# Phase C: where the layer-norm mean and variance are kept, and where the Vector engine's statistics steps sit in its turn

A Trainium2 kernel in raw Bass, reviewed for correctness before it was run.

## The reference

~~~python
import numpy as np
import jax
import jax.numpy as jnp
def _softmax(x, axis=-1):
    return jax.nn.softmax(x, axis=axis)
def _gelu(x):
    return jax.nn.gelu(x, approximate=True)
def _silu(x):
    return jax.nn.silu(x)
def _sigmoid(x):
    return jax.nn.sigmoid(x)
def _layernorm(x, axis=-1, eps=1e-05):
    m = jnp.mean(x, axis=axis, keepdims=True)
    v = jnp.var(x, axis=axis, keepdims=True)
    return (x - m) / jnp.sqrt(v + eps)
def _scatter_add(tgt, idx, src, axis=0):
    return tgt.at[idx].add(src)
def _segment_sum(src, seg, n):
    return jax.ops.segment_sum(src, seg, n)
kernel_name = 'mk_vit_tower_cls_d2_tok_img512_r4_858d69'
def setup_inputs(seed: int=0):
    np.random.seed(seed)
    _w = jnp.asarray
    def _rec_inputs():
        import jax
        import jax.numpy as jnp
        _rk = jax.random.key(seed)
        x = -0.000153849 + 1.00027 * jax.random.normal(jax.random.fold_in(_rk, 1), (4, 3, 224, 224), jnp.float32)
        cls_tok = 0.02 * jax.random.normal(jax.random.fold_in(_rk, 5), (1, 1, 128), jnp.float32)
        return (x, cls_tok)
    x, cls_tok = _rec_inputs()
    def _L0_tok_setup():
        import jax, jax.numpy as jnp
        import numpy as np
        PATCH = 4
        EMBED = 128
        BATCH = 32
        key = jax.random.key(seed)
        k1, k2, k3 = jax.random.split(key, 3)
        x = jax.random.normal(k1, (BATCH, 3, 64, 64), dtype=jnp.float32)
        W = jax.random.normal(k2, (EMBED, PATCH * PATCH * 3), dtype=jnp.float32) * 0.02
        b = jnp.zeros((EMBED,), dtype=jnp.float32)
        cls = jax.random.normal(k3, (1, 1, EMBED), dtype=jnp.float32)
        return {'x': x, 'W': W, 'b': b, 'cls': cls}
    _L0_tok_all = _L0_tok_setup()
    _L0_tok_in = {k: v for k, v in _L0_tok_all.items() if k in ('W', 'b', 'cls')}
    del _L0_tok_all
    def _L0_attn_setup():
        import jax, jax.numpy as jnp
        import numpy as np
        B, T, D_MODEL = (2, 256, 128)
        EXPAND = 2
        D_INNER = D_MODEL * EXPAND
        STATE = 16
        K_CONV = 4
        def _silu(v):
            return v * jax.nn.sigmoid(v)
        key = jax.random.key(seed)
        ks = jax.random.split(key, 10)
        sc = lambda k, shape: jax.random.normal(k, shape, jnp.float32) * 0.02
        return {'x': jax.random.normal(ks[0], (B, T, D_MODEL), jnp.float32), 'ln_g': jnp.ones((D_MODEL,), jnp.float32), 'ln_b': jnp.zeros((D_MODEL,), jnp.float32), 'W_in': sc(ks[1], (2 * D_INNER, D_MODEL)), 'conv_w': sc(ks[2], (D_INNER, 1, K_CONV)), 'conv_b': jnp.zeros((D_INNER,), jnp.float32), 'W_B': sc(ks[3], (STATE, D_INNER)), 'W_C': sc(ks[4], (STATE, D_INNER)), 'W_dt': sc(ks[5], (D_INNER, D_INNER)), 'b_dt': jax.random.uniform(ks[6], (D_INNER,), jnp.float32, -4.0, -1.0), 'log_A': jnp.broadcast_to(jnp.log(jnp.arange(1, STATE + 1, dtype=jnp.float32)), (D_INNER, STATE)), 'W_out': sc(ks[7], (D_MODEL, D_INNER))}
    _L0_attn_all = _L0_attn_setup()
    _L0_attn_in = {k: v for k, v in _L0_attn_all.items() if k in ('ln_g', 'ln_b', 'W_in', 'conv_w', 'conv_b', 'W_B', 'W_C', 'W_dt', 'b_dt', 'log_A', 'W_out')}
    del _L0_attn_all
    def _L0_ffn_setup():
        import jax, jax.numpy as jnp
        import numpy as np
        B, T, D = (4, 2048, 128)
        E, F, CAP = (8, 512, 1024)
        key = jax.random.key(seed)
        ks = jax.random.split(key, 6)
        s = 0.02
        return {'x': jax.random.normal(ks[0], (B, T, D), dtype=jnp.float32), 'Wr': jax.random.normal(ks[1], (D, E), dtype=jnp.float32) * s, 'W1': jax.random.normal(ks[2], (E, D, F), dtype=jnp.float32) * s, 'b1': jax.random.normal(ks[3], (E, F), dtype=jnp.float32) * s, 'W2': jax.random.normal(ks[4], (E, F, D), dtype=jnp.float32) * s, 'b2': jax.random.normal(ks[5], (E, D), dtype=jnp.float32) * s}
    _L0_ffn_all = _L0_ffn_setup()
    _L0_ffn_in = {k: v for k, v in _L0_ffn_all.items() if k in ('Wr', 'W1', 'b1', 'W2', 'b2')}
    del _L0_ffn_all
    def _L1_attn_setup():
        import jax, jax.numpy as jnp
        import numpy as np
        H = 8
        W = 64
        SHIFT = True
        DIM = 128
        SCALE = (DIM // H) ** (-0.5)
        key = jax.random.key(seed)
        k1, k2, k3, k4 = jax.random.split(key, 4)
        x = jax.random.normal(k1, (8, 1024, DIM), dtype=jnp.float32)
        w_qkv = jax.random.normal(k2, (3 * DIM, DIM), dtype=jnp.float32) * 0.02
        w_proj = jax.random.normal(k3, (DIM, DIM), dtype=jnp.float32) * 0.02
        b_proj = jax.random.normal(k4, (DIM,), dtype=jnp.float32) * 0.02
        return {'x': x, 'w_qkv': w_qkv, 'w_proj': w_proj, 'b_proj': b_proj}
    _L1_attn_all = _L1_attn_setup()
    _L1_attn_in = {k: v for k, v in _L1_attn_all.items() if k in ('w_qkv', 'w_proj', 'b_proj')}
    del _L1_attn_all
    def _L1_ffn_setup():
        import jax, jax.numpy as jnp
        import numpy as np
        B, T, C = (8, 256, 128)
        H = 256
        G, EG = (2, 4)
        E = G * EG
        K = 2
        LN_EPS = 1e-05
        def _swiglu(x):
            a, b = jnp.split(x, 2, axis=-1)
            return jax.nn.silu(a) * b
        key = jax.random.key(seed)
        ks = jax.random.split(key, 8)
        n = lambda k, shape, s: jax.random.normal(k, shape, dtype=jnp.float32) * s
        return {'x': n(ks[0], (B, T, C), 1.0), 'ln_scale': jnp.ones((C,), jnp.float32), 'ln_bias': jnp.zeros((C,), jnp.float32), 'shared_in_w': n(ks[1], (2 * H, C), 0.02), 'shared_out_w': n(ks[2], (C, H), 0.02), 'shared_out_b': jnp.zeros((C,), jnp.float32), 'expert_in_w': n(ks[3], (2 * H, C), 0.02), 'expert_out_weight': n(ks[4], (E, C, H), 0.02), 'expert_out_bias': jnp.zeros((E, C), jnp.float32), 'group_gate_w': n(ks[5], (G, C), 0.02), 'expert_gate_w': n(ks[6], (E, C), 0.02), 'group_bias': jnp.zeros((G,), jnp.float32), 'expert_bias': jnp.zeros((E,), jnp.float32)}
    _L1_ffn_all = _L1_ffn_setup()
    _L1_ffn_in = {k: v for k, v in _L1_ffn_all.items() if k in ('ln_scale', 'ln_bias', 'shared_in_w', 'shared_out_w', 'shared_out_b', 'expert_in_w', 'expert_out_weight', 'expert_out_bias', 'group_gate_w', 'expert_gate_w', 'group_bias', 'expert_bias')}
    del _L1_ffn_all
    return {'x': x, 'cls_tok': cls_tok, 'L0_tok_W': _L0_tok_in['W'], 'L0_tok_b': _L0_tok_in['b'], 'L0_tok_cls': _L0_tok_in['cls'], 'L0_attn_ln_g': _L0_attn_in['ln_g'], 'L0_attn_ln_b': _L0_attn_in['ln_b'], 'L0_attn_W_in': _L0_attn_in['W_in'], 'L0_attn_conv_w': _L0_attn_in['conv_w'], 'L0_attn_conv_b': _L0_attn_in['conv_b'], 'L0_attn_W_B': _L0_attn_in['W_B'], 'L0_attn_W_C': _L0_attn_in['W_C'], 'L0_attn_W_dt': _L0_attn_in['W_dt'], 'L0_attn_b_dt': _L0_attn_in['b_dt'], 'L0_attn_log_A': _L0_attn_in['log_A'], 'L0_attn_W_out': _L0_attn_in['W_out'], 'L0_ffn_Wr': _L0_ffn_in['Wr'], 'L0_ffn_W1': _L0_ffn_in['W1'], 'L0_ffn_b1': _L0_ffn_in['b1'], 'L0_ffn_W2': _L0_ffn_in['W2'], 'L0_ffn_b2': _L0_ffn_in['b2'], 'L1_attn_w_qkv': _L1_attn_in['w_qkv'], 'L1_attn_w_proj': _L1_attn_in['w_proj'], 'L1_attn_b_proj': _L1_attn_in['b_proj'], 'L1_ffn_ln_scale': _L1_ffn_in['ln_scale'], 'L1_ffn_ln_bias': _L1_ffn_in['ln_bias'], 'L1_ffn_shared_in_w': _L1_ffn_in['shared_in_w'], 'L1_ffn_shared_out_w': _L1_ffn_in['shared_out_w'], 'L1_ffn_shared_out_b': _L1_ffn_in['shared_out_b'], 'L1_ffn_expert_in_w': _L1_ffn_in['expert_in_w'], 'L1_ffn_expert_out_weight': _L1_ffn_in['expert_out_weight'], 'L1_ffn_expert_out_bias': _L1_ffn_in['expert_out_bias'], 'L1_ffn_group_gate_w': _L1_ffn_in['group_gate_w'], 'L1_ffn_expert_gate_w': _L1_ffn_in['expert_gate_w'], 'L1_ffn_group_bias': _L1_ffn_in['group_bias'], 'L1_ffn_expert_bias': _L1_ffn_in['expert_bias']}
def reference(x, cls_tok, L0_tok_W, L0_tok_b, L0_tok_cls, L0_attn_ln_g, L0_attn_ln_b, L0_attn_W_in, L0_attn_conv_w, L0_attn_conv_b, L0_attn_W_B, L0_attn_W_C, L0_attn_W_dt, L0_attn_b_dt, L0_attn_log_A, L0_attn_W_out, L0_ffn_Wr, L0_ffn_W1, L0_ffn_b1, L0_ffn_W2, L0_ffn_b2, L1_attn_w_qkv, L1_attn_w_proj, L1_attn_b_proj, L1_ffn_ln_scale, L1_ffn_ln_bias, L1_ffn_shared_in_w, L1_ffn_shared_out_w, L1_ffn_shared_out_b, L1_ffn_expert_in_w, L1_ffn_expert_out_weight, L1_ffn_expert_out_bias, L1_ffn_group_gate_w, L1_ffn_expert_gate_w, L1_ffn_group_bias, L1_ffn_expert_bias):
    import jax
    import jax.numpy as jnp
    def _L0_tok_ref(x, W, b, cls):
        import jax, jax.numpy as jnp
        import numpy as np
        PATCH = 4
        EMBED = 128
        BATCH = 32
        B, C, H, Wd = x.shape
        p = PATCH
        nh, nw = (H // p, Wd // p)
        patches = x.reshape(B, C, nh, p, nw, p)
        patches = patches.transpose(0, 2, 4, 1, 3, 5)
        patches = patches.reshape(B, nh * nw, C * p * p)
        proj = jnp.einsum('bld,ed->ble', patches, W) + b
        cls_tok = jnp.broadcast_to(cls, (B, 1, EMBED))
        return jnp.concatenate([cls_tok, proj], axis=1)
    def _L0_attn_ref(x, ln_g, ln_b, W_in, conv_w, conv_b, W_B, W_C, W_dt, b_dt, log_A, W_out):
        import jax, jax.numpy as jnp
        import numpy as np
        B, T, D_MODEL = (2, 256, 128)
        EXPAND = 2
        D_INNER = D_MODEL * EXPAND
        STATE = 16
        K_CONV = 4
        def _silu(v):
            return v * jax.nn.sigmoid(v)
        residual = x
        mu = x.mean(-1, keepdims=True)
        var = x.var(-1, keepdims=True)
        xn = (x - mu) * jax.lax.rsqrt(var + 1e-05) * ln_g + ln_b
        xz = xn @ W_in.T
        x_main, z = jnp.split(xz, 2, axis=-1)
        xc = jnp.transpose(x_main, (0, 2, 1))
        xc = jax.lax.conv_general_dilated(xc, conv_w, window_strides=(1,), padding=[(K_CONV - 1, 0)], dimension_numbers=('NCH', 'OIH', 'NCH'), feature_group_count=D_INNER) + conv_b[None, :, None]
        x_main = _silu(jnp.transpose(xc, (0, 2, 1)))
        xf = x_main.astype(jnp.float32)
        Bt = xf @ W_B.T
        Ct = xf @ W_C.T
        dt = jax.nn.softplus(xf @ W_dt.T + b_dt)
        A = -jnp.exp(log_A)
        dA = jnp.exp(A[None, None] * dt[..., None])
        dBx = dt[..., None] * Bt[:, :, None, :] * xf[..., None]
        def comb(c1, c2):
            a1, b1 = c1
            a2, b2 = c2
            return (a1 * a2, a2 * b1 + b2)
        _, h = jax.lax.associative_scan(comb, (dA, dBx), axis=1)
        y = (h * Ct[:, :, None, :]).sum(-1).astype(x.dtype)
        out = y * _silu(z) @ W_out.T
        return residual + out
    def _L0_ffn_ref(x, Wr, W1, b1, W2, b2):
        import jax, jax.numpy as jnp
        import numpy as np
        B, T, D = (4, 2048, 128)
        E, F, CAP = (8, 512, 1024)
        Bb, Tt, Dd = x.shape
        N = Bb * Tt
        C = min(CAP, N)
        x_flat = x.reshape(N, Dd)
        logits = x_flat @ Wr
        probs = jax.nn.softmax(logits, axis=0)
        vals, idx = jax.lax.top_k(probs.T, C)
        selected = x_flat[idx]
        h = jax.nn.gelu(jnp.einsum('ecd,edf->ecf', selected, W1) + b1[:, None, :], approximate=False)
        out_e = jnp.einsum('ecf,efd->ecd', h, W2) + b2[:, None, :]
        weighted = vals[..., None] * out_e
        output = jnp.zeros_like(x_flat).at[idx.reshape(-1)].add(weighted.reshape(-1, Dd))
        return output.reshape(Bb, Tt, Dd)
    def _L1_attn_ref(x, w_qkv, w_proj, b_proj):
        import jax, jax.numpy as jnp
        import numpy as np
        H = 8
        W = 64
        SHIFT = True
        DIM = 128
        SCALE = (DIM // H) ** (-0.5)
        B, N, C = x.shape
        if SHIFT:
            x = jnp.roll(x, -W // 2, axis=1)
        pad = (W - N % W) % W
        if pad:
            x = jnp.pad(x, ((0, 0), (0, pad), (0, 0)))
        nw = x.shape[1] // W
        xw = x.reshape(B * nw, W, C)
        qkv = xw @ w_qkv.T
        qkv = qkv.reshape(B * nw, W, 3, H, C // H)
        q, k, v = (qkv[:, :, 0], qkv[:, :, 1], qkv[:, :, 2])
        attn = jnp.einsum('bwhd,bwgd->bwhg', q, k) * SCALE
        attn = jax.nn.softmax(attn, axis=-1)
        out = jnp.einsum('bwhg,bwgd->bwhd', attn, v)
        out = out.transpose(0, 2, 1, 3).reshape(B * nw, W, C)
        out = out @ w_proj.T + b_proj
        out = out.reshape(B, nw * W, C)[:, :N]
        if SHIFT:
            out = jnp.roll(out, W // 2, axis=1)
        return out
    def _L1_ffn_ref(x, ln_scale, ln_bias, shared_in_w, shared_out_w, shared_out_b, expert_in_w, expert_out_weight, expert_out_bias, group_gate_w, expert_gate_w, group_bias, expert_bias):
        import jax, jax.numpy as jnp
        import numpy as np
        B, T, C = (8, 256, 128)
        H = 256
        G, EG = (2, 4)
        E = G * EG
        K = 2
        LN_EPS = 1e-05
        def _swiglu(x):
            a, b = jnp.split(x, 2, axis=-1)
            return jax.nn.silu(a) * b
        Bx, Tx, Cx = x.shape
        S = Bx * Tx
        flat = x.reshape(S, Cx)
        mu = flat.mean(-1, keepdims=True)
        var = ((flat - mu) ** 2).mean(-1, keepdims=True)
        flat = (flat - mu) * jax.lax.rsqrt(var + LN_EPS) * ln_scale + ln_bias
        h_shared = _swiglu(flat @ shared_in_w.T)
        out_shared = h_shared @ shared_out_w.T + shared_out_b
        g_logits = flat @ group_gate_w.T + group_bias
        g_idx = jnp.argmax(g_logits, axis=-1)
        e_logits = (flat @ expert_gate_w.T).reshape(S, G, EG)
        e_sel = jnp.take_along_axis(e_logits, g_idx[:, None, None], axis=1)[:, 0, :]
        e_sel = e_sel + expert_bias.reshape(G, EG)[g_idx]
        e_probs = jax.nn.softmax(e_sel, axis=-1)
        topv, topi = jax.lax.top_k(e_probs, K)
        topv = topv / (topv.sum(-1, keepdims=True) + 1e-08)
        disp = g_idx[:, None] * EG + topi
        h_expert = _swiglu(flat @ expert_in_w.T)
        rows = jnp.arange(S)[:, None]
        comb = jnp.zeros((S, E), flat.dtype).at[rows, disp].add(topv)
        cnt = jnp.zeros((S, E), flat.dtype).at[rows, disp].add(1.0)
        routed = cnt @ expert_out_bias
        for e in range(E):
            routed = routed + comb[:, e:e + 1] * (h_expert @ expert_out_weight[e].T)
        return (out_shared + routed).reshape(Bx, Tx, Cx)
    h = _L0_tok_ref(x, L0_tok_W, L0_tok_b, L0_tok_cls)
    h = jnp.concatenate([jnp.broadcast_to(cls_tok, (h.shape[0], 1, h.shape[2])), h], axis=1)
    h = h + _L0_attn_ref(_layernorm(h, axis=-1), L0_attn_ln_g, L0_attn_ln_b, L0_attn_W_in, L0_attn_conv_w, L0_attn_conv_b, L0_attn_W_B, L0_attn_W_C, L0_attn_W_dt, L0_attn_b_dt, L0_attn_log_A, L0_attn_W_out)
    h = h + _L0_ffn_ref(_layernorm(h, axis=-1), L0_ffn_Wr, L0_ffn_W1, L0_ffn_b1, L0_ffn_W2, L0_ffn_b2)
    h = h + _L1_attn_ref(_layernorm(h, axis=-1), L1_attn_w_qkv, L1_attn_w_proj, L1_attn_b_proj)
    h = h + _L1_ffn_ref(_layernorm(h, axis=-1), L1_ffn_ln_scale, L1_ffn_ln_bias, L1_ffn_shared_in_w, L1_ffn_shared_out_w, L1_ffn_shared_out_b, L1_ffn_expert_in_w, L1_ffn_expert_out_weight, L1_ffn_expert_out_bias, L1_ffn_group_gate_w, L1_ffn_expert_gate_w, L1_ffn_group_bias, L1_ffn_expert_bias)
    return h
_drawn_inputs = setup_inputs
def setup_inputs(seed=0):
    import zlib
    import numpy as np
    out = dict(_drawn_inputs(seed))
    spreads = {'L0_tok_b': (0.0, 0.1),
     'L0_attn_ln_g': (1.0, 0.6),
     'L0_attn_ln_b': (0.0, 0.8),
     'L0_attn_conv_b': (0.0, 0.8),
     'L1_ffn_ln_scale': (1.0, 0.2),
     'L1_ffn_ln_bias': (0.0, 0.1),
     'L1_ffn_shared_out_b': (0.0, 0.8),
     'L1_ffn_expert_out_bias': (0.0, 0.628),
     'L1_ffn_group_bias': (0.0, 0.1),
     'L1_ffn_expert_bias': (0.0, 0.1)}
    factors = {'cls_tok': 48.238,
     'L0_attn_W_in': 8.0,
     'L0_attn_conv_w': 8.0,
     'L0_attn_W_B': 8.0,
     'L0_attn_W_C': 8.0,
     'L0_attn_W_dt': 8.0,
     'L0_attn_b_dt': 8.0,
     'L0_attn_log_A': 8.0,
     'L0_attn_W_out': 8.0,
     'L0_ffn_Wr': 64.0,
     'L0_ffn_W1': 64.0,
     'L0_ffn_b1': 64.0,
     'L0_ffn_W2': 64.0,
     'L0_ffn_b2': 200.0,
     'L1_ffn_shared_in_w': 7.672,
     'L1_ffn_shared_out_w': 7.713,
     'L1_ffn_expert_in_w': 8.0,
     'L1_ffn_expert_out_weight': 8.0,
     'L0_tok_cls': 17.52}
    for name, (base, spread) in spreads.items():
        noise = np.random.default_rng([zlib.crc32(name.encode()), seed]).standard_normal(out[name].shape)
        drawn = base * np.exp(spread * noise) if base else spread * noise
        out[name] = jnp.asarray(drawn.astype(out[name].dtype))
    for name, factor in factors.items():
        out[name] = (out[name] * factor).astype(out[name].dtype)
    return out
~~~

## The kernel before

This version failed with a data race:

~~~text
PsumBankConflict: PSUM bank conflict (core 0): DVE WRITE(c_p_R) and the earlier Activation READ(c_p_R) both use PSUM bank 1, partitions 0-31, and nothing orders them: the earlier instruction is Activation instruction #1786 and engine DVE is only synchronized with Activation instructions through #1785. Two engines may not access one 2048-byte PSUM bank within the same 32-partition quadrant at the same time, reads included and whether or not their bytes overlap (here partitions 0-127 on Activation and 0-127 on DVE): the bank is one single-ported RAM per partition and the hardware does not arbitrate. On trn2 the NEFF runs to completion and NRT reports TRAINIUM_NC_ERROR_TYPE_PSUM_COLLISION (NRT_EXEC_COMPLETED_WITH_ERR, code 1004), a colliding read can return corrupted data and a colliding Activation or DVE write is mostly dropped; measured for every pairing of a PE write, an Activation read or write and a DVE read or write in one block, clean across quadrants and across banks. Order the two with a semaphore wait, or put them on different banks. (neuron-cc's scheduler fences such pairs, in a pass concourse does not run; Tile serializes the accesses to each PSUM bank.)
Prior Instruction I-14636 : ACT Activation wait:S[c_route]>=8 out=[dt.float32@c_eexp_set:[[16, 128], [1, 16]]] in=[dt.float32@c_p_R_set+92:[[512, 128], [1, 16]], 0, 1, 0] func=ActivationFunctionType.Exp  update:S[c_gexp]++1
[cut]
~~~

Parts that the change does not touch are left out, as marked.

~~~python
from contextlib import ExitStack
import numpy as np
import concourse.bass as bass
from concourse import mybir
from concourse.alu_op_type import AluOpType as ALU
F32 = mybir.dt.float32
BF16 = mybir.dt.bfloat16
I32 = mybir.dt.int32
U32 = mybir.dt.uint32
ACT = mybir.ActivationFunctionType
AX = mybir.AxisListType
ds = bass.ds
P = 128
BATCH = 4
D = 128
DI = 256
NS = 16
KC = 4
PV = 48
NPATCH = 3136
T = NPATCH + 2
NTOK = BATCH * T
W = 448
W0 = W + 2
NCH = NPATCH // W
NTURN = BATCH * NCH
TT = 112
NT = W // TT
SHIFT = 32
RPI = 3200
RB = RPI
ROWS = BATCH * RB + SHIFT
EPS = 1e-5
E0 = 8
CAP = 1024
FF = 512
SPAN = 785
NLG = 16 * SPAN
# ... lines 39 to 42 left out
WORK_ORDER = (("tok", 0, "pre"), ("cen", 1, "pre"), ("var", 0, "pre"), ("out", 0, "post"), ("xm0", 1, "pre"),
# ... lines 44 to 67 left out
def build(nc, a, out, upto="C", debug=None):
    debug = debug or {}
    with ExitStack() as ctx:
        def sb(name, shape, dt=F32):
            return ctx.enter_context(nc.sbuf_tensor(name, shape, dt))
        def ps(name, shape, dt=F32):
            return ctx.enter_context(nc.psum_tensor(name, shape, dt))
        def sem(name):
            return ctx.enter_context(nc.semaphore(name))
        def dram(name, shape, dt=F32):
            return debug[name] if name in debug else nc.dram_tensor(name, shape, dt, kind="Internal").ap()
# ... lines 79 to 125 left out
def phase_a(nc, ctx, mem, a, h_rows, n_rows, logits, progs):
    def sb(name, shape, dt=F32):
        return mem.enter_context(nc.sbuf_tensor("a_" + name, shape, dt))
    def ps(name, shape, dt=F32):
        return mem.enter_context(nc.psum_tensor("a_" + name, shape, dt))
    def sem(name):
        return ctx.enter_context(nc.semaphore("a_" + name))
    DA_RING, DBX_RING, HC_RING, C_RING, C_PART = 3, 3, 3, 8, 4
# ... lines 134 to 188 left out
    c_rows = [nc.dram_tensor(f"c_rows{s}", [NS, W0], F32, kind="Internal").ap() for s in range(2)]
# ... lines 190 to 201 left out
    N_WEIGHTS = 10
# ... lines 203 to 593 left out
def phase_b(nc, ctx, mem, a, h_rows, n_rows, logits, after_a, progs):
    def sb(name, shape, dt=F32):
        return mem.enter_context(nc.sbuf_tensor("b_" + name, shape, dt))
    def ps(name, shape, dt=F32):
        return mem.enter_context(nc.psum_tensor("b_" + name, shape, dt))
    def sem(name):
        return ctx.enter_context(nc.semaphore("b_" + name))
    TILES = CAP // P
    FT = FF // P
    ROW_BITS = 14
    MOVE_BITS = 11
    WIDE = CAP + SPAN
# ... lines 606 to 610 left out
    eq = sb("eq", [P, SPAN])
    rank = sb("rank", [P, SPAN])
    place = sb("place", [P, SPAN])
    iota = sb("iota", [P, SPAN])
# ... lines 615 to 625 left out
    ident = sb("ident", [P, P])
    small = sb("small", [P, 16])
    digit, trial, pick = (sb(n, [P, 3], I32) for n in ("digit", "trial", "pick"))
    reach = sb("reach", [P, 3])
# ... lines 630 to 658 left out
    LOADS = 8
    SEARCH_STEPS, SEARCH_OPS = 16, 9
# ... lines 661 to 675 left out
    def vector(dve):
        after_a(dve)
        count = [0]
        def do(i):
            count[0] += 1
            i.then_inc(s_dve, 1)
            dve.wait_ge(s_dve, count[0])
        dve.memset(small[:, 11:12], 0.0).then_inc(s_out_mm, 2 * TILES)
        dve.memset(small[:, 12:13], 0.0).then_inc(s_hid, 2)
        dve.memset(small[:, 13:14], 0.0).then_inc(s_og, 2)
        do(dve.memset(ones[:], 1.0))
        do(dve.memset(zeros[:], 0))
        do(dve.memset(lists[0][:], 0))
        dve.wait_ge(s_in, 16 * (LOADS + 1))
        do(dve.tensor_reduce(small[:, 0:1], x[:], AX.X, ALU.max))
        progs["n_rowmax"] = count[0]
        dve.wait_ge(s_pe, 1)
# ... lines 693 to 696 left out
        dve.wait_ge(s_pe, 2)
        do(dve.tensor_scalar(small[:, 1:2], p_small[:, 128:129], -1.0, None, ALU.mult))
        progs["n_negmax"] = count[0]
        do(dve.tensor_scalar(tmp[:], x[:], 0.0, 0.0, ALU.is_ge, ALU.add, accum_out=small[:, 3:4]))
        progs["n_count0"] = count[0]
        dve.wait_ge(s_pe, 3)
        do(dve.tensor_scalar(small[:, 6:7], p_small[:, 129:130], float(CAP), None, ALU.is_ge))
        do(dve.tensor_scalar(smalli[:, 0:1], small[:, 6:7], -1.0, None, ALU.add))
        do(dve.memset(smalli[:, 1:2], 0))
        for k in range(3):
# ... lines 707 to 709 left out
        STEP = SEARCH_OPS
# ... lines 711 to 728 left out
        thr = smalli[:, 4:5].bitcast(F32)
        do(dve.tensor_scalar(gt[:], x[:], thr, 0.0, ALU.is_gt, ALU.add, accum_out=small[:, 3:4]))
        do(dve.tensor_scalar(eq[:], x[:], thr, None, ALU.is_equal))
        do(dve.tensor_tensor_scan(rank[:], ones[:], eq[:], 0.0, ALU.mult, ALU.add))
        do(dve.tensor_copy(small[:, 4:5], rank[:, SPAN - 1:SPAN]))
        progs["n_eq"] = count[0]
        dve.wait_ge(s_pe, 5 + SEARCH_STEPS)
        do(dve.tensor_copy(small[:, 8:9], p_small[:, 129:130]))
        do(dve.tensor_tensor(small[:, 9:10], p_small[:, 130:131], small[:, 8:9], ALU.add))
        do(dve.tensor_scalar(rank[:], rank[:], small[:, 9:10], float(CAP), ALU.add, ALU.is_le))
        do(dve.tensor_tensor(eq[:], eq[:], rank[:], ALU.mult))
        do(dve.tensor_tensor(gt[:], gt[:], eq[:], ALU.add))
        do(dve.tensor_copy(chosen[:], gt[:]))
        do(dve.tensor_tensor_scan(rank[:], ones[:], gt[:], 0.0, ALU.mult, ALU.add))
        do(dve.tensor_copy(small[:, 5:6], rank[:, SPAN - 1:SPAN]))
        progs["n_sel"] = count[0]
        dve.wait_ge(s_pe, 7 + SEARCH_STEPS)
        do(dve.tensor_scalar(place[:], rank[:], p_small[:, 131:132], None, ALU.add))
        do(dve.tensor_tensor(place[:], iota[:], place[:], ALU.subtract))
        do(dve.tensor_copy(entry[:], place[:]))
# ... lines 749 to 765 left out
        progs["n_list"] = count[0]
        do(dve.reciprocal(small[:, 10:11], p_small[:, 132:133]))
        for j, c in enumerate((1, 10)):
            do(dve.tensor_copy(wide_col[:, j, :], small[:, c:c + 1].to_broadcast([P, P])))
        progs["n_wide"] = count[0]
        dve.wait_ge(s_pe, 8 + SEARCH_STEPS)
# ... lines 772 to 790 left out
    def scalar(act):
        act.wait_ge(s_dve, progs["n_negmax"])
        act.activation(tmp_a[:], x[:], ACT.Exp, bias=small[:, 1:2], accum_out=small[:, 2:3]).then_inc(s_act, 1)
        act.preload_act_table_set("gelu_and_others")
        with act.Fori(0, E0 // 2) as j:
# ... lines 796 to 808 left out
    def tensor(pe):
        pe.wait_ge(s_dve, progs["n_rowmax"])
        pe.matmul(p_small[0:1, 0:P], small[:, 0:1], ident[:], start=True, stop=True).then_inc(s_pe, 1)
        pe.wait_ge(s_dve, progs["n_row"])
        pe.matmul(p_small[:, 128:129], row[:], ones[0:1, 0:1], start=True, stop=True).then_inc(s_pe, 1)
        pe.wait_ge(s_dve, progs["n_count0"])
        pe.matmul(p_small[:, 129:130], group[:], small[:, 3:4], start=True, stop=True).then_inc(s_pe, 1)
        with pe.Fori(0, SEARCH_STEPS) as r:
            pe.wait_ge(s_dve, r * SEARCH_OPS + (progs["n_search"] + 4))
            pe.matmul(p_small[:, 129:132], group[:], reach[:], start=True, stop=True).then_inc(s_pe, 1)
        pe.wait_ge(s_dve, progs["n_eq"])
        pe.matmul(p_small[:, 129:130], group[:], small[:, 3:4], start=True, stop=True).then_inc(s_pe, 1)
        pe.matmul(p_small[:, 130:131], before[:], small[:, 4:5], start=True, stop=True).then_inc(s_pe, 1)
        pe.wait_ge(s_dve, progs["n_sel"])
        pe.matmul(p_small[:, 131:132], before[:], small[:, 5:6], start=True, stop=True).then_inc(s_pe, 1)
        pe.wait_ge(s_act, 1)
        pe.matmul(p_small[:, 132:133], group[:], small[:, 2:3], start=True, stop=True).then_inc(s_pe, 1)
        pe.wait_ge(s_dve, progs["n_wide"])
        for i in range(TILES):
# ... lines 828 to 862 left out
        def gather(e, s):
            pool.wait_ge(s_mine, e * 2 + 2)
            for i in range(TILES):
                pool.indirect_dma_start(xg[s][i][:], None, n_rows[:, :],
                                        bass.IndirectOffsetOnAxis(ap=idx[s][:, i:i + 1], axis=0)
                                        ).then_inc(s_gather[s], 16)
        def scatter(e, s):
            need(pool, s_scatter, e * 16 * TILES)
            for i in range(TILES):
                pool.wait_ge(s_og, e * TILES + (i + 3))
                pool.indirect_dma_start(h_rows[:, :], bass.IndirectOffsetOnAxis(ap=idx[s][:, i:i + 1], axis=0),
                                        og[s][i][:], None, compute_op=ALU.add).then_inc(s_scatter, 16)
        gather(0, 0)
        for e in range(E0):
            if e + 1 < E0:
                gather(e + 1, (e + 1) % 2)
            scatter(e, e % 2)
    progs.update(b_sync=sync, b_scalar=scalar, b_vector=vector, b_gpsimd=gpsimd, b_tensor=tensor)
    return lambda eng: eng.wait_ge(s_scatter, 16 * TILES * E0)
GT = 4
GW = GT * P
NG = BATCH * RPI // GW
NH, DH = 8, 16
E1, EG = 8, 4
HF = 256
NGATE = 2 + E1
NC = 104
BANK_ORDER = (("n3", "T", "A"), ("up0", "W0", "U"), ("up1", "W1", "U"), ("trans", "M", "X"), ("qkv0", "T", "A"),
              ("gates", "R", "U"), ("up2", "W0", "U"), ("up3", "W1", "U"), ("qkv1", "T", "A"), ("o", "T", "N"),
              ("acc", "ACC", "X"), ("qkv2", "T", "A"), ("up4", "W0", "U"), ("up5", "W1", "U"), ("qkv3", "T", "A"),
              ("cb0", "CB0", "X"), ("cb1", "CB1", "X"), ("up6", "W0", "U"), ("up7", "W1", "U"), ("cb2", "CB0", "X"),
              ("cb3", "CB1", "X"), ("proj", "M", "N"), ("cb4", "CB0", "X"), ("cen", "M", "N"), ("cb5", "CB1", "X"),
              ("cb6", "CB0", "X"), ("var", "T", "N"), ("cb7", "CB1", "X"))
STAGES = ("X", "U", "N", "A", "L")
def group_turns():
    for b in range(-4, NG):
        yield [b + k if 0 <= b + k < NG else None for k in range(5)]
def bank_table():
    nth, done = {}, {}
    for turn in group_turns():
        at = dict(zip(STAGES, turn))
        for use, bank, stage in BANK_ORDER:
            c = at[stage]
            if c is not None:
                nth[use, c] = bank, done.get(bank, 0)
                done[bank] = done.get(bank, 0) + 1
    return nth
def phase_c(nc, ctx, mem, a, h_rows, out, after_b, progs):
    def sb(name, shape, dt=F32):
        return mem.enter_context(nc.sbuf_tensor("c_" + name, shape, dt))
    def ps(name, shape, dt=F32):
        return mem.enter_context(nc.psum_tensor("c_" + name, shape, dt))
    def sem(name):
        return ctx.enter_context(nc.semaphore("c_" + name))
    SC_RING = 3
    ident, cen_w, mean_w = sb("ident", [P, P]), sb("cen_w", [P, P]), sb("mean_w", [P, P])
    w_qkv = sb("w_qkv", [P, 3 * D])
    w_proj = sb("w_proj", [P, D])
    w_up = sb("w_up", [P, 4 * HF])
    w_so = sb("w_so", [P, 2, D])
    w_ex = sb("w_ex", [P, 2, E1 * D])
    w_gate = sb("w_gate", [P, NGATE])
    gate_b = sb("gate_b", [P, NGATE])
    bias9 = sb("bias9", [E1 + 1, D])
    cols = sb("cols", [P, 3])
    eps_cols = sb("eps_cols", [P, 2])
    picks = sb("picks", [P, E1])
    sel_e = sb("sel_e", [P, E1, P], BF16)
    earlier = sb("earlier", [P, GT, EG, EG])
    later = sb("later", [P, GT, EG, EG])
    x = [sb(f"x{s}", [P, GT, D]) for s in range(3)]
    stats = sb("stats", [P, GT, 6])
    marker = sb("marker", [1, 1])
    lnv, rstd, shift = (sb(n, [P, GT]) for n in ("lnv", "rstd", "shift"))
    n3 = sb("n3", [P, GT, D])
    nt = sb("nt", [P, GW])
    qkv = sb("qkv", [P, GT, 3 * D])
    prod = [sb(f"prod{j}", [P, NH * NH * DH]) for j in range(GT)]
    score = sb("score", [P, GT * NH, NH])
    top = sb("top", [P, GT * NH])
    expo = sb("expo", [P, GT * NH, NH])
    denom = sb("denom", [P, GT * NH])
    prob = sb("prob", [P, GT * NH, NH])
    o = sb("o", [P, GT, D])
    ot = sb("ot", [P, 8, GT * 16])
    dealt = [sb(f"dealt{s}", [P, NH, GT * 16]) for s in range(2)]
    sq, lv, u = (sb(n, [P, GW]) for n in ("sq", "lv", "u"))
    h3 = [sb(f"h3{s}", [P, GW]) for s in range(3)]
    fl = [sb(f"fl{s}", [P, GW]) for s in range(2)]
    act_half = [sb(f"act_half{i}", [P, GW]) for i in range(2)]
    hid = [sb(f"hid{s}", [P, 4, GW]) for s in range(2)]
    cc = sb("cc", [P, GT, P])
    c_t = sb("c_t", [E1 + 1, GW])
    c_b = sb("c_b", [P, GW], BF16)
    sc = sb("sc", [P, SC_RING, 2, GW])
    res = [sb(f"res{s}", [P, GW]) for s in range(2)]
    heads = [nc.dram_tensor(f"heads{s}", [P, 8, GT * 16], F32, kind="Internal").ap() for s in range(2)]
    banks = {n: ps("p_" + n, [P, 512]) for n in ("T", "R", "M", "W0", "W1", "ACC", "CB0", "CB1")}
    route = banks["R"]
    taken_cols = [64]
    def small(*shape):
        n = 1
        for v in shape:
            n *= v
        first = taken_cols[0]
        taken_cols[0] += n
        v = route[:, first:first + n]
        if len(shape) == 2:
            v = v.rearrange("p (a b) -> p a b", a=shape[0])
        if len(shape) == 3:
            v = v.rearrange("p (a b c) -> p a b c", a=shape[0], b=shape[1])
        return v
    gate0, in1, in0 = small(GT, 1), small(GT, 1), small(GT, 1)
    ea, esel, ep_p = (small(GT, EG) for _ in range(3))
    gmax, gsum, ginv, tsum, tinv = (small(GT) for _ in range(5))
    ge, gtt = small(GT, EG, EG), small(GT, EG, EG)
    rank, mv = small(GT, EG), small(GT, 2)
    gate = sb("gate", [P, GT, NGATE])
    eb, eown, eexp, ep, sel, etop, share = (sb(n, [P, GT, EG]) for n in ("eb", "eown", "eexp", "ep", "sel", "etop",
                                                                          "share"))
    gts = sb("gts", [P, GT, EG, EG])
    assert taken_cols[0] <= 512
    s_in, s_const = sem("in"), sem("const")
    s_x = [sem(f"x{s}") for s in range(3)]
    s_heads, s_dealt, s_res = ([sem(f"{n}{s}") for s in range(2)] for n in ("heads", "dealt", "res"))
    s_full = {n: sem("full_" + n) for n in banks}
    s_free = {n: sem("free_" + n) for n in banks}
    s_stats, s_mv, s_lnv, s_rstd, s_shift, s_n3 = map(sem, ("stats", "mv", "lnv", "rstd", "shift", "n3"))
    s_qk, s_score, s_top, s_dif, s_exp, s_den, s_inv, s_prob, s_pv, s_o = map(
        sem, ("qk", "score", "top", "dif", "exp", "den", "inv", "prob", "pv", "o"))
    s_sq, s_lv, s_r12, s_fl = map(sem, ("sq", "lv", "r12", "fl"))
    s_route, s_gexp, s_c_b, s_c_r, s_c_m, s_comb, s_ex = map(
        sem, ("route", "gexp", "c_b", "c_r", "c_m", "comb", "ex"))
    LOADS = 13
    R_DIF, R_END = 8, 24
    nth = bank_table()
    turns = list(group_turns())
    def result(eng, use, c):
        bank, n = nth[use, c]
        eng.wait_ge(s_full[bank], n + 1)
        return s_free[bank]
    def taken(eng, use, c):
        bank, n = nth[use, c]
        eng.wait_ge(s_free[bank], n + 1)
    def tile_of(use, c):
        return banks[nth[use, c][0]]
    def sync(sp):
        after_b(sp)
        for dst, name in ((ident, "ident"), (w_qkv, "w_qkv"), (w_proj, "w_proj"), (w_up, "w_up"), (w_gate, "w_gate"),
                          (bias9, "bias9"), (cols, "cols_c"), (w_so, "w_so"), (w_ex, "w_ex"),
                          (earlier, "earlier"), (later, "later"), (picks, "picks_e")):
            sp.dma_start(dst[:], a[name]).then_inc(s_in, 16)
        sp.dma_start(gate_b[:], a["gate_b"].rearrange("o n -> (o n)").partition_broadcast(P)).then_inc(s_in, 16)
        for X, U, N, A, L in turns:
            if L is not None:
                if L >= 3:
                    result(sp, "proj", L - 3)
                sp.dma_start(x[L % 3][:], h_rows[L * GW + SHIFT:(L + 1) * GW + SHIFT, :].rearrange(
                    "(j p) d -> p j d", p=P)).then_inc(s_x[L % 3], 16)
            if N is not None:
                s, k = N % 2, N // 2 + 1
                taken(sp, "o", N)
                sp.dma_start(heads[s], ot[:]).then_inc(s_heads[s], 16)
                sp.wait_ge(s_heads[s], k * 16)
                for j in range(8):
                    sp.dma_start(dealt[s][j * DH:(j + 1) * DH, :, :],
                                 heads[s][:, j, :].rearrange("(h d) c -> d h c", d=DH)).then_inc(s_dealt[s], 16)
            if X is not None:
                taken(sp, "acc", X)
                sp.dma_start(out[:, X * GW:(X + 1) * GW], res[X % 2][:]).then_inc(s_res[X % 2], 16)
        for s in range(2):
            sp.wait_ge(s_res[s], 16 * ((NG + 1 - s) // 2))
    def tensor(pe):
        def begin(use, c):
            bank, n = nth[use, c]
            need(pe, s_free[bank], n)
            return banks[bank]
        def end(use, c, mm):
            mm.then_inc(s_full[nth[use, c][0]], 1)
        pe.wait_ge(s_in, 16 * LOADS)
        pe.wait_ge(s_const, 2)
        for X, U, N, A, L in turns:
            def up(m):
                if U is not None:
                    if m == 0:
                        pe.wait_ge(s_fl, U + 1)
                    p = begin(f"up{m}", U)
                    end(f"up{m}", U, pe.matmul(p[:], w_up[:, m * P:(m + 1) * P], fl[U % 2][:], start=True, stop=True))
# ... lines 1051 to 1165 left out
    def scalar(act):
# ... lines 1167 to 1169 left out
        for X, U, N, A, L in turns:
# ... lines 1171 to 1220 left out
            if L is not None:
                act.wait_ge(s_mv, L + 1)
                act.activation(lnv[:], mv[:, :, 1], ACT.Ln, bias=eps_cols[:, 0:1]).then_inc(s_lnv, 1)
                act.wait_ge(s_lnv, L + 1)
                act.activation(rstd[:], lnv[:], ACT.Exp, scale=-0.5).then_inc(s_rstd, 1)
# ... lines 1226 to 1245 left out
    def vector(dve):
# ... lines 1247 to 1254 left out
        dve.tensor_copy(sel_e[:], picks[:].unsqueeze(2).to_broadcast([P, E1, P])).then_inc(s_const, 1)
        wide = [P, GT, EG]
        square = [P, GT, EG, EG]
        three = [P, GT, 3, EG]
        heads2 = [P, GT * NH, NH]
        for X, U, N, A, L in turns:
            steps = [0]
            def do(i):
                steps[0] += 1
                i.then_inc(s_route, 1)
                dve.wait_ge(s_route, U * R_END + steps[0])
            def stats_of():
                if L is not None:
                    dve.wait_ge(s_x[L % 3], (L // 3 + 1) * 16)
                    for j in range(GT):
                        i = dve.bn_stats(stats[:, j, :], x[L % 3][:, j, :])
                    i.then_inc(s_stats, 1)
                    dve.wait_ge(s_stats, L + 1)
                    dve.memset(marker[:], 0.0)
                    for j in range(GT):
                        i = dve.bn_aggr(mv[:, j, :], stats[:, j, :])
                    i.then_inc(s_mv, 1)
            def less_mean():
                if L is not None:
                    dve.wait_ge(s_rstd, L + 1)
                    dve.wait_ge(s_mv, L + 1)
                    need(dve, s_n3, L)
                    dve.scalar_tensor_tensor(out=shift[:], in0=mv[:, :, 0], scalar=-1.0, in1=rstd[:], op0=ALU.mult,
                                             op1=ALU.mult).then_inc(s_shift, 1)
            def hidden(i):
                if U is not None:
                    taken(dve, f"up{2 * i}", U)
                    free = result(dve, f"up{2 * i + 1}", U)
                    dve.tensor_tensor(hid[U % 2][:, i, :], act_half[i % 2][:], tile_of(f"up{2 * i + 1}", U)[:], ALU.mult
                                      ).then_inc(free, 1)
            def split_mid():
                if X is not None:
                    dve.wait_ge(s_c_b, 2 * X + 2)
                    p = tile_of("trans", X)
                    dve.tensor_tensor(p[64:NC, :], p[64:NC, :], c_b[64:NC, :], ALU.subtract).then_inc(s_c_r, 1)
            def split_low():
                if X is not None:
                    dve.wait_ge(s_c_m, X + 1)
                    dve.tensor_tensor(c_b[96:NC, :], tile_of("trans", X)[96:NC, :], c_b[96:NC, :], ALU.subtract
                                      ).then_inc(s_free["M"], 1)
            def scale(e):
                if X is not None:
                    k = X * E1 + e
                    free = result(dve, f"cb{e}", X)
                    if k >= SC_RING:
                        old = k - SC_RING
                        if old % E1 == E1 - 1:
                            result(dve, "acc", old // E1)
                        else:
                            dve.wait_ge(s_ex, old // E1 * (E1 - 1) + old % E1 + 1)
                    dve.tensor_tensor(sc[:, k % SC_RING, :, :], hid[X % 2][:, 2:4, :],
                                      tile_of(f"cb{e}", X)[:].unsqueeze(1).to_broadcast([P, 2, GW]), ALU.mult
                                      ).then_inc(free, 1)
            def finish():
                if X is not None:
                    free = result(dve, "acc", X)
                    if X >= 2:
                        dve.wait_ge(s_res[X % 2], (X // 2) * 16)
                    dve.tensor_tensor(res[X % 2][:], tile_of("acc", X)[:], h3[X % 3][:], ALU.add).then_inc(free, 1)
            def sum_scores(j):
                if A is not None:
                    dve.wait_ge(s_qk, A * GT + (j + 1))
                    dve.tensor_reduce(score[:, j * NH:(j + 1) * NH, :],
                                      prod[j][:].rearrange("p (h g d) -> p h g d", h=NH, g=NH), AX.X, ALU.add
                                      ).then_inc(s_score, 1)
            def less_top():
                if A is not None:
                    dve.wait_ge(s_score, A * GT + GT)
                    dve.tensor_reduce(top[:], score[:], AX.X, ALU.max).then_inc(s_top, 1)
                    dve.wait_ge(s_top, A + 1)
                    dve.tensor_tensor(score[:], score[:], top[:].unsqueeze(2).to_broadcast(heads2), ALU.subtract
                                      ).then_inc(s_dif, 1)
            def probs():
                if A is not None:
                    dve.wait_ge(s_exp, A + 1)
                    dve.tensor_reduce(denom[:], expo[:], AX.X, ALU.add).then_inc(s_den, 1)
                    dve.wait_ge(s_den, A + 1)
                    dve.reciprocal(denom[:], denom[:]).then_inc(s_inv, 1)
                    dve.wait_ge(s_inv, A + 1)
                    dve.tensor_tensor(prob[:], expo[:], denom[:].unsqueeze(2).to_broadcast(heads2), ALU.mult
                                      ).then_inc(s_prob, 1)
            def sum_values(c, j):
                if c is not None:
                    dve.wait_ge(s_pv, c * GT + (j + 1))
                    if c:
                        result(dve, "o", c - 1)
                    dve.tensor_reduce(o[:, j, :], prod[j][:].rearrange("p (h g) -> p h g", g=NH), AX.X, ALU.add
                                      ).then_inc(s_o, 1)
            def rescale():
                if N is not None:
                    dve.wait_ge(s_r12, N + 1)
                    dve.scalar_tensor_tensor(out=u[:], in0=tile_of("cen", N)[:], scalar=(1 + EPS) ** -0.5, in1=lv[:],
                                             op0=ALU.mult, op1=ALU.mult).then_inc(s_free["M"], 1)
            def choose_group():
                free = result(dve, "gates", U)
                raw = tile_of("gates", U)[:, 0:GT * 16].rearrange("p (j k) -> p j k", k=16)
                do(dve.tensor_tensor(gate0, raw[:, :, 0:1], gate_b[:, 0:1].unsqueeze(1).to_broadcast([P, GT, 1]), ALU.add))
                dve.tensor_tensor(gate[:], raw[:, :, 0:NGATE], gate_b[:].unsqueeze(1).to_broadcast([P, GT, NGATE]),
                                  ALU.add).then_inc(free, 1)
                taken(dve, "gates", U)
                do(dve.tensor_tensor(in1, gate[:, :, 1:2], gate0, ALU.is_gt))
                do(dve.tensor_scalar(in0, in1, -1.0, 1.0, ALU.mult, ALU.add))
                do(dve.tensor_tensor(ea, gate[:, :, 2:2 + EG], in0.to_broadcast(wide), ALU.mult))
                do(dve.tensor_tensor(eb[:], gate[:, :, 2 + EG:2 + 2 * EG], in1.to_broadcast(wide), ALU.mult))
                do(dve.tensor_tensor(eown[:], ea, eb[:], ALU.add))
                do(dve.tensor_reduce(gmax, eown[:], AX.X, ALU.max))
                do(dve.tensor_tensor(esel, eown[:], gmax.unsqueeze(2).to_broadcast(wide), ALU.subtract))
            def choose_experts():
                dve.wait_ge(s_gexp, U + 1)
                do(dve.tensor_reduce(gsum, eexp[:], AX.X, ALU.add))
                do(dve.reciprocal(ginv, gsum))
                by_sum = ginv.unsqueeze(2).to_broadcast(wide)
                do(dve.tensor_tensor(ep[:], eexp[:], by_sum, ALU.mult))
                do(dve.tensor_tensor(ep_p, eexp[:], by_sum, ALU.mult))
                other = ep[:].unsqueeze(2).to_broadcast(square)
                own = ep_p.unsqueeze(3).to_broadcast(square)
                do(dve.tensor_tensor(ge, other, own, ALU.is_ge))
                do(dve.tensor_tensor(gtt, other, own, ALU.is_gt))
                do(dve.tensor_tensor(ge, ge, earlier[:], ALU.mult))
                do(dve.tensor_tensor(gts[:], gtt, later[:], ALU.mult))
                do(dve.tensor_tensor(ge, ge, gts[:], ALU.add))
                do(dve.tensor_reduce(rank, ge, AX.X, ALU.add))
                do(dve.tensor_scalar(sel[:], rank, 2.0, None, ALU.is_lt))
                do(dve.tensor_tensor(etop[:], ep_p, sel[:], ALU.mult))
                do(dve.tensor_reduce(tsum, etop[:], AX.X, ALU.add))
                do(dve.tensor_scalar(tsum, tsum, 1e-8, None, ALU.add))
                do(dve.reciprocal(tinv, tsum))
                do(dve.tensor_tensor(share[:], etop[:], tinv.unsqueeze(2).to_broadcast(wide), ALU.mult))
                if U:
                    result(dve, "trans", U - 1)
                for g, inside in enumerate((in0, in1)):
                    dve.tensor_tensor(cc[:, :, g * EG:(g + 1) * EG], sel[:], inside.to_broadcast(wide), ALU.mult)
                    copies = cc[:, :, 32:P].rearrange("p j (r k) -> p j r k", k=32)[:, :, :, g * EG:(g + 1) * EG]
                    i = dve.tensor_tensor(
                        copies, share[:].unsqueeze(2).to_broadcast(three), inside.unsqueeze(3).to_broadcast(three), ALU.mult)
                i.then_inc(s_comb, 1)
            sum_values(N, 3)
            hidden(0)
            split_mid()
            hidden(1)
            if U is not None:
                choose_group()
            split_low()
            hidden(2)
            sum_scores(0)
            hidden(3)
            sum_scores(1)
            scale(0)
            scale(1)
            sum_scores(2)
            scale(2)
            sum_scores(3)
            less_top()
            scale(3)
            stats_of()
            probs()
            scale(4)
            less_mean()
            scale(5)
            scale(6)
            rescale()
            scale(7)
            if U is not None:
                choose_experts()
            sum_values(A, 0)
            sum_values(A, 1)
            finish()
            sum_values(A, 2)
    def gpsimd(pool):
        for X, U, N, A, L in turns:
            for j in range(GT) if A is not None else ():
                taken(pool, f"qkv{j}", A)
                need(pool, s_o, A * GT + (j + 1 - GT))
                q, k = qkv[:, j, 0:D], qkv[:, j, D:2 * D]
                pool.tensor_tensor(prod[j][:].rearrange("p (h g d) -> p h g d", h=NH, g=NH),
                                   q.rearrange("p (h d) -> p h d", d=DH).unsqueeze(2).to_broadcast([P, NH, NH, DH]),
                                   k.rearrange("p (g d) -> p g d", d=DH).unsqueeze(1).to_broadcast([P, NH, NH, DH]),
                                   ALU.mult).then_inc(s_qk, 1)
            for j in range(GT) if A is not None else ():
                pool.wait_ge(s_prob, A + 1)
                v = qkv[:, j, 2 * D:3 * D]
                pool.tensor_tensor(prod[j][:].rearrange("p (h d g) -> p h d g", h=NH, g=NH),
                                   prob[:, j * NH:(j + 1) * NH, :].unsqueeze(2).to_broadcast([P, NH, DH, NH]),
                                   v.rearrange("p (g d) -> p d g", d=DH).unsqueeze(1).to_broadcast([P, NH, DH, NH]),
                                   ALU.mult).then_inc(s_pv, 1)
    progs.update(c_sync=sync, c_scalar=scalar, c_vector=vector, c_gpsimd=gpsimd, c_tensor=tensor)
def lay_out(i):
    f = {k: np.asarray(v) for k, v in i.items()}
    x = f["x"].reshape(BATCH, 3, 56, 4, 56, 4).transpose(1, 3, 5, 0, 2, 4).reshape(PV, BATCH * NPATCH)
    halves = lambda v: v.reshape(2, P, -1).transpose(1, 0, 2)
    wb, wc = f["L0_attn_W_B"], f["L0_attn_W_C"]
    z = np.zeros_like(wb)
    wbc = halves(np.concatenate([wb, z, wc, z, wb, z, wb, z], 0).T)
    cols = np.concatenate([
        f["L0_tok_b"][:, None], f["cls_tok"].reshape(D, 1), f["L0_tok_cls"].reshape(D, 1),
        f["L0_attn_ln_g"][:, None], f["L0_attn_ln_b"][:, None], f["L0_attn_conv_b"].reshape(2, P).T,
        f["L0_attn_b_dt"].reshape(2, P).T, halves(f["L0_attn_log_A"]).reshape(P, 2 * NS)], 1)
    picks = np.zeros((P, NS), np.float32)
    for first in (0, 64, 96):
        picks[first:first + NS] = np.eye(NS)
    m = {"patches": x, "wtok": f["L0_tok_W"].T, "cols": cols, "w_in": f["L0_attn_W_in"].T,
         "ident": np.eye(P, dtype=np.float32), "picks": picks, "w_bc": wbc, "w_dt": halves(f["L0_attn_W_dt"].T),
         "taps": f["L0_attn_conv_w"].reshape(DI, KC).T,
         "w_out": halves(f["L0_attn_W_out"].T), "w_r": f["L0_ffn_Wr"]}
    part, col = np.arange(P)[:, None], np.arange(SPAN)[None, :]
    token = np.minimum(part % 16 * SPAN + col, NTOK - 1)
    image, t = token // T, token % T
    m["rows"] = (image * RB + np.where(t < SHIFT, t + T, t)).astype(np.int32)
    m["iota"] = np.broadcast_to(CAP + 1 + col, (P, SPAN)).astype(np.float32)
    q = np.arange(P)
    same = q[:, None] // 16 == q[None, :] // 16
    m["group"] = same.astype(np.float32)
    m["before"] = (same & (q[:, None] < q[None, :])).astype(np.float32)
    m["member"] = (q[:, None] // 16 == np.arange(E0)[None, :]).astype(np.float32)
    m["first"] = (q[:, None] == 16 * np.arange(E0)[None, :]).astype(np.float32)
    m["w1"] = f["L0_ffn_W1"].reshape(E0 * D, FF)
    m["w2"] = f["L0_ffn_W2"].reshape(E0, FF // P, P, D).transpose(0, 2, 1, 3).reshape(E0 * P, FF)
    m["b1"] = f["L0_ffn_b1"].reshape(E0, FF // P, P).transpose(0, 2, 1).reshape(E0 * P, FF // P)
    m["b2"] = f["L0_ffn_b2"]
    m["w_qkv"] = f["L1_attn_w_qkv"].T
    m["w_proj"] = f["L1_attn_w_proj"].T
    pairs = lambda v: v.reshape(2, 2, P, D).transpose(1, 0, 2, 3).reshape(4 * P, D)
    m["w_up"] = np.concatenate([pairs(f["L1_ffn_shared_in_w"]), pairs(f["L1_ffn_expert_in_w"])], 0).T
    m["w_so"] = halves(f["L1_ffn_shared_out_w"].T)
    m["w_ex"] = halves(f["L1_ffn_expert_out_weight"].transpose(2, 0, 1).reshape(HF, E1 * D))
    m["w_gate"] = np.concatenate([f["L1_ffn_group_gate_w"], f["L1_ffn_expert_gate_w"]], 0).T
    m["gate_b"] = np.concatenate([f["L1_ffn_group_bias"], f["L1_ffn_expert_bias"]])[None]
    m["bias9"] = np.concatenate([f["L1_ffn_expert_out_bias"], f["L1_ffn_shared_out_b"][None]], 0)
    m["cols_c"] = np.stack([f["L1_attn_b_proj"], f["L1_ffn_ln_scale"], f["L1_ffn_ln_bias"]], 1)
    e = np.arange(EG)
    m["earlier"] = np.broadcast_to(e[None, :] < e[:, None], (P, GT, EG, EG)).astype(np.float32)
    m["later"] = np.broadcast_to(e[None, :] > e[:, None], (P, GT, EG, EG)).astype(np.float32)
    m["picks_e"] = np.zeros((P, E1), np.float32)
    for first in (32, 64, 96):
        m["picks_e"][first:first + E1] = np.eye(E1)
    return {k: np.ascontiguousarray(v) for k, v in m.items()}
def kernel(**inputs):
# ... lines 1497 to 1500 left out
    args = {k: nc.dram_tensor(f"in_{k}", v.shape, mybir.dt.from_np(v.dtype), kind="ExternalInput").ap()
            for k, v in arrays.items()}
    rolled = nc.dram_tensor("rolled", (D, BATCH * RPI), F32, kind="ExternalOutput").ap()
# ... lines 1504 to 1508 left out
~~~

## The change

The per-token mean and variance move from the routing PSUM bank into their own SBUF tile, so the Vector engine no longer touches that bank while the Scalar engine takes the gate exponentials from it. The statistics of the next group are issued earlier in the turn, and the shift computation moves ahead of the wait for the attention exponentials. The Scalar engine then gets its variance input sooner, and the Vector engine does useful work before that wait.

~~~diff
--- before.py
+++ after.py
@@ -930,9 +930,9 @@
     sel_e = sb("sel_e", [P, E1, P], BF16)
     earlier = sb("earlier", [P, GT, EG, EG])
     later = sb("later", [P, GT, EG, EG])
     x = [sb(f"x{s}", [P, GT, D]) for s in range(3)]
-    stats = sb("stats", [P, GT, 6])
+    stats, mv = sb("stats", [P, GT, 6]), sb("mv", [P, GT, 2])
     marker = sb("marker", [1, 1])
     lnv, rstd, shift = (sb(n, [P, GT]) for n in ("lnv", "rstd", "shift"))
     n3 = sb("n3", [P, GT, D])
     nt = sb("nt", [P, GW])
@@ -975,9 +975,9 @@
     gate0, in1, in0 = small(GT, 1), small(GT, 1), small(GT, 1)
     ea, esel, ep_p = (small(GT, EG) for _ in range(3))
     gmax, gsum, ginv, tsum, tinv = (small(GT) for _ in range(5))
     ge, gtt = small(GT, EG, EG), small(GT, EG, EG)
-    rank, mv = small(GT, EG), small(GT, 2)
+    rank = small(GT, EG)
     gate = sb("gate", [P, GT, NGATE])
     eb, eown, eexp, ep, sel, etop, share = (sb(n, [P, GT, EG]) for n in ("eb", "eown", "eexp", "ep", "sel", "etop",
                                                                           "share"))
     gts = sb("gts", [P, GT, EG, EG])
@@ -1329,8 +1329,9 @@
                     dve.wait_ge(s_top, A + 1)
                     dve.tensor_tensor(score[:], score[:], top[:].unsqueeze(2).to_broadcast(heads2), ALU.subtract
                                       ).then_inc(s_dif, 1)
             def probs():
+                less_mean()
                 if A is not None:
                     dve.wait_ge(s_exp, A + 1)
                     dve.tensor_reduce(denom[:], expo[:], AX.X, ALU.add).then_inc(s_den, 1)
                     dve.wait_ge(s_den, A + 1)
@@ -1406,16 +1407,15 @@
             sum_scores(1)
             scale(0)
             scale(1)
             sum_scores(2)
+            stats_of()
             scale(2)
             sum_scores(3)
             less_top()
             scale(3)
-            stats_of()
             probs()
             scale(4)
-            less_mean()
             scale(5)
             scale(6)
             rescale()
             scale(7)
~~~

## The check

The check is the build for the chip, then a run in the instruction-level simulator with its race detector on. The run must end, and the outputs must be finite and agree with the reference within bounds. The ways it can end:

A. it passes
B. a data race: two accesses to the same memory (SBUF, PSUM or DRAM) that nothing orders, a PSUM bank conflict among them
C. a semaphore race: a wait that different increments can meet, or an increment or clear that is not ordered with a wait and can change what the wait sees
D. deadlock or hang: instructions wait on each other for ever, whether the build finds the cycle, the simulator stops, or the run times out
E. NaN or inf turns up in an output or on the way
F. wrong values: finite, but they differ from the reference by more than the check allows
G. a read of memory that was never written or still holds another tile's data, or an access out of bounds
H. the build refuses the kernel: no space, an operand or instruction that the hardware rules do not allow, or a check of the builder such as low-precision accumulation
I. the chip stops the program with an error

## The review, before the run

**The reported conflict.** The Activation read at `c_p_R+92` is `esel`: columns start at 64, `gate0, in1, in0` take 12, `ea` takes 16, so `esel` starts at 92. It is read after step 8 of `s_route`. In the old turn the Vector engine next wrote bank R with `bn_aggr(mv...)`, ahead of `dve.wait_ge(s_gexp, U + 1)`. The Trainium skill's PSUM page makes any such pair on one bank and quadrant a collision, whichever columns are used.

With `mv` in SBUF, the Vector calls between `choose_group` and `choose_experts` touch these:
- `split_low` and `rescale`: bank M
- `hidden`: W1
- `scale`: CB0/CB1
- sums, `stats_of`, `less_mean`, `probs`: SBUF only

The next access to R is `gsum`, after `s_gexp`. This is closed.

**Bank R against TensorE.** `s_free["R"]` rises early, when `gate` is formed, while later steps still write R. The next `gates` matmul comes after `trans` in `BANK_ORDER`. `trans` needs `cc`, which `s_comb` announces after the last read of `in0`/`in1`. The PE wait on `s_comb` is in omitted code, but this order is unchanged.

**Route counts.** `choose_group` makes 8 `do` calls and `choose_experts` 16. That matches `R_DIF, R_END = 8, 24`.

**`mv`, one buffer.**
- Writer: `bn_aggr`. Readers: Activation Ln after `s_mv >= L+1`, and Vector `less_mean`, which also waits on `s_mv`.
- Reuse: the next `bn_aggr` follows `less_mean`'s wait `s_rstd >= L+1`, which follows the Ln. Safe for the Ln's read.

**`stats`.** `bn_aggr` waits on `s_stats`. The next `bn_stats` follows the `s_mv` wait in the previous turn. Safe.

**`rstd`, `shift`.** Activation rewrites `rstd` only after the next `s_mv`, which the Vector queue issues after the old `less_mean`. `shift` is guarded by `need(dve, s_n3, L)`. Both hold in the new order.

**Calls per turn.** `less_mean()` sits before `if A is not None`, so it also runs in turn b = -4, where only L exists. The old call is gone, so `s_shift` still rises once per L. `stats_of` is likewise called once.

**Earlier `stats_of`.** It waits for `s_x[L % 3]`. Sync issues that load first in the turn, after `proj` of L-3, which belongs to the previous turn. Sync's earlier work needs only steps from before this turn, such as the previous turn's `finish`. No cycle.

**Earlier `less_mean`: the least trusted place.** The Vector engine now waits for `s_rstd` before `scale(4)`; previously it waited after. `cb6` reuses CB0 and needs `scale(4)` to have read `cb4`. `var` comes after `cb6` on TensorE. If the Scalar stream evacuated `var` before its `if L is not None` block, the cycle would be `less_mean` → Ln/Exp → `var` → `cb6` → `scale(4)` → `less_mean`.

The visible code does not settle that order. Two things argue against the cycle:
- The old turn put `less_mean` two scales before `rescale`, which waits for `s_r12`. That suits Scalar doing the L block before the `var` work.
- About twenty lines follow the L block, enough for the `var` logarithm and exponential, `n3` and `fl`.

Other likely Scalar work ahead of the L block depends on earlier Vector steps. The attention Exp needs `s_dif` from `less_top`. `cen` follows `cb4`, which needs `scale(2)`. The gate Exp needs `choose_group`. All precede the new `less_mean`.

**Build rules.** `mv` costs 32 bytes per partition; phase C's listed tiles come to about 121 KiB. The `shift` instruction now has two SBUF inputs, both starting at partition 0, so the different-quadrant hang on the Trainium skill's VectorE page does not apply. Tensor and semaphore sharing the name `c_mv` follows existing pairs such as `c_stats`. `taken_cols` shrinks by 8.

**Values.** The arithmetic is unchanged and `mv` is fully written before use. The old run probably stopped at the first turn that has both U and L, so later turns carry some untested risk.

Chances: A 75%, B 8%, C 2%, D 9%, E 1%, F 2%, G 1%, H 1%, I 1%.

Forecast: A

## The result

The version passed the check.

## Why

**Bank R between the Vector and Scalar engines.** The failing read is the gate exponential. The message puts it at `c_p_R_set+92`, which is where `esel` starts: 64, plus 12 columns for `gate0, in1, in0`, plus 16 for `ea`. It waits for `S[c_route]>=8`. The Vector engine counts `U * R_END + steps[0]` with `R_END` 24, so 8 belongs to U = 0. That is turn b = -1, the first turn with a U, and L is 3 there.

In the old turn the Vector engine's next write to bank R after `choose_group` was `bn_aggr` into `mv`. It came before `dve.wait_ge(s_gexp, U + 1)`, so nothing ordered it after the exponential. The printed message does not name the Vector instruction. By the printed order, `bn_aggr` is the only Vector write to R in that stretch.

Now `mv` is `sb("mv", [P, GT, 2])`. The next Vector access to R is `gsum`, behind the wait on `s_gexp`. Moving `stats_of` while leaving `mv` in the bank would not have helped, because the new position is also before that wait (not run).

**`mv`, `stats` and `rstd`, one buffer each.** `bn_aggr` raises `s_mv`; the Ln on Scalar and `less_mean` on Vector both wait for `L + 1`. The next `bn_aggr` sits behind the previous `less_mean`, whose `dve.wait_ge(s_rstd, L + 1)` is met only after the Ln has read `mv`. Scalar rewrites `rstd` only after the next `s_mv`, which the Vector queue raises after the previous `less_mean` has read `rstd`.

**Place of the `less_mean()` call.** It stands at the top of `probs`, before `if A is not None`. In turn b = -4 only L = 0 exists, so a call inside that test would have skipped the first `shift`. Leaving the old call in would have raised `s_shift` twice per group, so a wait for `L + 1` could pass early. Neither slip was run.

**Order of the two calls.** `less_mean` waits for `s_rstd`, which hangs on the Ln, which waits for `s_mv`, which `stats_of` raises on the same Vector queue. `stats_of` still comes first: before `scale(2)`, against after `scale(3)`. The reverse order would have left the Vector queue waiting for an increment behind it (not run).

**A cycle through the Scalar engine.** Vector now waits for `s_rstd` before `scale(4)`. `cb6` reuses `CB0` after `cb4`, and `var` follows `cb6` in `BANK_ORDER`. If TensorE issues its matmuls in that order and Scalar had handled `var` ahead of the L block, the engines would have waited in a circle. The run ended, so the orders in the lines left out do not close that circle. The lines that would show this by reading are left out.

**What stays open.** The move to SBUF and the two reorderings were tested together. The old message and the code give the move as the cure for the conflict. No run shows the effect of the reorderings alone, and nothing shown measures time. The previous run reported at U = 0; that the later turns are also ordered rests on this pass.

## On a chip

No chip run is shown, so agreement and time on the device are open. The Trainium skill's SBUF page says a VectorE instruction with two SBUF inputs contends with a GpSimd instruction that reads SBUF, and the `shift` instruction now has two such inputs; this is a matter of waiting, not of values.

## The review in hindsight

The forecast was right. The deciding step was listing the Vector calls between `choose_group` and `choose_experts` with the bank each touches, and finding that the next access to R is `gsum`, after `s_gexp`. The list leaves out `less_top`, which touches only `score` and `top` in SBUF, so the finding stands. Tracing the `rstd` → Ln → `mv` chain through the next trip closed the reuse questions between the Vector and Scalar engines for `mv` and `rstd`.

The cycle through `var` was rightly named as the least trusted place. The arguments against it were indirect, such as "About twenty lines follow the L block", and the missing lines allowed no better.

Two small gaps remain. "The old run probably stopped at the first turn that has both U and L" was left as a guess, although `wait:S[c_route]>=8` with `R_END` 24 fixes U = 0 and so b = -1. The review also took `need(dve, s_n3, L)` only as a guard for `shift`. That wait moved earlier too, so it needed the same test for a cycle as `s_rstd`. Its producer is in lines left out, and the pass shows that it held.

## What to carry to other kernels

When small temporaries of several engines share one PSUM bank, list every access to that bank between a cross-engine read and the wait for its completion. Different columns do not help, as the conflict message says. When a wait moves earlier in an engine's queue, follow it back to its producer, and check that no step on that path needs work the move has placed behind the wait. A helper called from a new place also needs its count checked in the first trips, where some stages are absent.
